# A change to a kernel

A Trainium2 kernel in Tile for eight cores. Each change is traced through the code before it is run; then its result is given, and at the end why.

## The reference

~~~python
import numpy as np
import jax
import jax.numpy as jnp
def _softmax(x, axis=-1):
    return jax.nn.softmax(x, axis=axis)
def _gelu(x):
    return jax.nn.gelu(x, approximate=True)
def _silu(x):
    return jax.nn.silu(x)
def _sigmoid(x):
    return jax.nn.sigmoid(x)
def _layernorm(x, axis=-1, eps=1e-05):
    m = jnp.mean(x, axis=axis, keepdims=True)
    v = jnp.var(x, axis=axis, keepdims=True)
    return (x - m) / jnp.sqrt(v + eps)
def _scatter_add(tgt, idx, src, axis=0):
    return tgt.at[idx].add(src)
def _segment_sum(src, seg, n):
    return jax.ops.segment_sum(src, seg, n)
kernel_name = 'mk_xattn_ffn_d1_seqx_r8_167d5c'
def setup_float32(seed: int=0):
    np.random.seed(seed)
    _w = jnp.asarray
    def _rec_inputs():
        import jax
        import jax.numpy as jnp
        _rk = jax.random.key(0)
        x = 7.22e-05 + 1 * jax.random.normal(jax.random.fold_in(_rk, 1), (32, 128, 128), jnp.float32)
        _lenS = 128 - jax.random.randint(jax.random.fold_in(_rk, 7), (32,), 0, max(1, 128 // 4) + 1, jnp.int32)
        _lenS2 = 128 - jax.random.randint(jax.random.fold_in(_rk, 8), (32,), 0, max(1, 128 // 4) + 1, jnp.int32)
        _ctx_1024P = jax.random.normal(jax.random.fold_in(_rk, 11), (32, 16, 128), jnp.float32)
        _ctx_1024c = jax.random.dirichlet(jax.random.fold_in(_rk, 511), 0.3 * jnp.ones((16,), jnp.float32), (32, 128))
        _ctx_1024t = jnp.einsum('bsk,bkd->bsd', _ctx_1024c, _ctx_1024P)
        _ctx_1024t = _ctx_1024t * jax.lax.rsqrt(jnp.mean(jnp.square(_ctx_1024t)) + 1e-12) * 0.953939
        ctx_1024 = 4.13588e-05 + 0.999923 * (_ctx_1024t + 0.3 * jax.random.normal(jax.random.fold_in(_rk, 611), (32, 128, 128), jnp.float32))
        return (x, ctx_1024)
    x, ctx_1024 = _rec_inputs()
    def _L0_xattn_setup():
        import jax, jax.numpy as jnp
        import numpy as np
        HIDDEN = 128
        HEADS = 16
        HEAD_DIM = HIDDEN // HEADS
        key = jax.random.key(0)
        ks = jax.random.split(key, 12)
        B, S, D = (4, 256, HIDDEN)
        scale = 1.0 / np.sqrt(D)
        inp = {'q': jax.random.normal(ks[0], (B, S, D), jnp.float32), 'k': jax.random.normal(ks[1], (B, S, D), jnp.float32), 'v': jax.random.normal(ks[2], (B, S, D), jnp.float32), 'Wq': jax.random.normal(ks[3], (D, D), jnp.float32) * scale, 'bq': jnp.zeros((D,), jnp.float32), 'Wk': jax.random.normal(ks[4], (D, D), jnp.float32) * scale, 'bk': jnp.zeros((D,), jnp.float32), 'Wv': jax.random.normal(ks[5], (D, D), jnp.float32) * scale, 'bv': jnp.zeros((D,), jnp.float32), 'Wo': jax.random.normal(ks[6], (D, D), jnp.float32) * scale, 'bo': jnp.zeros((D,), jnp.float32)}
        return inp
    _L0_xattn_all = _L0_xattn_setup()
    _L0_xattn_in = {k: v for k, v in _L0_xattn_all.items() if k in ('Wq', 'bq', 'Wk', 'bk', 'Wv', 'bv', 'Wo', 'bo')}
    del _L0_xattn_all
    def _L0_ffn_setup():
        import jax, jax.numpy as jnp
        import numpy as np
        TOP_K = 2
        CAP_FACTOR = 1.25
        MIN_CAPACITY = 4
        key = jax.random.key(0)
        k1, k2, k3, k4 = jax.random.split(key, 4)
        B, T, C, E = (8, 256, 128, 8)
        x = jax.random.normal(k1, (B, T, C), dtype=jnp.float32)
        w_g = jax.random.normal(k2, (E, C), dtype=jnp.float32) * 0.02
        c_fc = jax.random.normal(k3, (E, C, 4 * C), dtype=jnp.float32) * 0.02
        c_proj = jax.random.normal(k4, (E, 4 * C, C), dtype=jnp.float32) * 0.02
        return {'x': x, 'w_g': w_g, 'c_fc': c_fc, 'c_proj': c_proj}
    _L0_ffn_all = _L0_ffn_setup()
    _L0_ffn_in = {k: v for k, v in _L0_ffn_all.items() if k in ('w_g', 'c_fc', 'c_proj')}
    del _L0_ffn_all
    return {'x': x, 'ctx_1024': ctx_1024, 'L0_xattn_Wq': _L0_xattn_in['Wq'], 'L0_xattn_bq': _L0_xattn_in['bq'], 'L0_xattn_Wk': _L0_xattn_in['Wk'], 'L0_xattn_bk': _L0_xattn_in['bk'], 'L0_xattn_Wv': _L0_xattn_in['Wv'], 'L0_xattn_bv': _L0_xattn_in['bv'], 'L0_xattn_Wo': _L0_xattn_in['Wo'], 'L0_xattn_bo': _L0_xattn_in['bo'], 'L0_ffn_w_g': _L0_ffn_in['w_g'], 'L0_ffn_c_fc': _L0_ffn_in['c_fc'], 'L0_ffn_c_proj': _L0_ffn_in['c_proj']}
def reference_float32(x, ctx_1024, L0_xattn_Wq, L0_xattn_bq, L0_xattn_Wk, L0_xattn_bk, L0_xattn_Wv, L0_xattn_bv, L0_xattn_Wo, L0_xattn_bo, L0_ffn_w_g, L0_ffn_c_fc, L0_ffn_c_proj):
    import jax
    import jax.numpy as jnp
    def _L0_xattn_ref(q, k, v, Wq, bq, Wk, bk, Wv, bv, Wo, bo):
        import jax, jax.numpy as jnp
        import numpy as np
        HIDDEN = 128
        HEADS = 16
        HEAD_DIM = HIDDEN // HEADS
        B, S, D = q.shape
        H, Dh = (HEADS, HEAD_DIM)
        Q = q @ Wq + bq
        K = k @ Wk + bk
        V = v @ Wv + bv
        Qh = Q.reshape(B, S, H, Dh).transpose(0, 2, 1, 3)
        Kh = K.reshape(B, S, H, Dh).transpose(0, 2, 1, 3)
        Vh = V.reshape(B, S, H, Dh).transpose(0, 2, 1, 3)
        scores = jnp.einsum('bhqd,bhkd->bhqk', Qh, Kh) / jnp.sqrt(jnp.float32(Dh))
        attn = jax.nn.softmax(scores, axis=-1)
        ctx = jnp.einsum('bhqk,bhkd->bhqd', attn, Vh)
        out = ctx.transpose(0, 2, 1, 3).reshape(B, S, D)
        return out @ Wo + bo
    def _L0_ffn_ref(x, w_g, c_fc, c_proj):
        import jax, jax.numpy as jnp
        import numpy as np
        TOP_K = 2
        CAP_FACTOR = 1.25
        MIN_CAPACITY = 4
        B, T, C = x.shape
        E = w_g.shape[0]
        N = B * T
        capacity = max(MIN_CAPACITY, int(CAP_FACTOR * N * TOP_K / E))
        xf = x.reshape(N, C)
        logits = xf @ w_g.T
        top_logits, top_idx = jax.lax.top_k(logits, TOP_K)
        router_probs = jax.nn.softmax(top_logits, axis=-1)
        oh = jax.nn.one_hot(top_idx, E, dtype=jnp.int32)
        oh_t = oh.transpose(1, 0, 2).reshape(TOP_K * N, E)
        pos = jnp.cumsum(oh_t, axis=0).reshape(TOP_K, N, E).transpose(1, 0, 2)
        rank = jnp.sum((pos - 1) * oh, axis=-1)
        valid = rank < capacity
        probs_masked = router_probs * valid.astype(router_probs.dtype)
        rank_c = jnp.clip(rank, 0, capacity - 1)
        contrib = xf[:, None, :] * valid[..., None].astype(xf.dtype)
        buf = jnp.zeros((E, capacity, C), dtype=xf.dtype).at[top_idx, rank_c].add(contrib)
        h = jnp.einsum('ecd,edf->ecf', buf, c_fc)
        h = jnp.square(jax.nn.relu(h))
        expert_out = jnp.einsum('ecf,efd->ecd', h, c_proj)
        gathered = expert_out[top_idx, rank_c]
        out = jnp.sum(gathered * probs_masked[..., None], axis=1)
        return out.reshape(B, T, C)
    x = x + _L0_xattn_ref(_layernorm(x, axis=-1), ctx_1024, ctx_1024, L0_xattn_Wq, L0_xattn_bq, L0_xattn_Wk, L0_xattn_bk, L0_xattn_Wv, L0_xattn_bv, L0_xattn_Wo, L0_xattn_bo)
    x = x + _L0_ffn_ref(_layernorm(x, axis=-1), L0_ffn_w_g, L0_ffn_c_fc, L0_ffn_c_proj)
    return x
_drawn_inputs = setup_float32
def setup_float32(seed=0):
    import zlib
    import numpy as np
    out = dict(_drawn_inputs(seed))
    spreads = {'L0_xattn_bq': (0.0, 0.346),
     'L0_xattn_bk': (0.0, 0.8),
     'L0_xattn_bv': (0.0, 0.1),
     'L0_xattn_bo': (0.0, 0.1)}
    factors = {'L0_ffn_w_g': 3.722, 'L0_ffn_c_fc': 3.583, 'L0_ffn_c_proj': 3.301}
    for name, (base, spread) in spreads.items():
        noise = np.random.default_rng([zlib.crc32(name.encode()), seed]).standard_normal(out[name].shape)
        drawn = base * np.exp(spread * noise) if base else spread * noise
        out[name] = jnp.asarray(drawn.astype(out[name].dtype))
    for name, factor in factors.items():
        out[name] = (out[name] * factor).astype(out[name].dtype)
    return out
def setup_inputs():
    return {k: jnp.asarray(v).astype(jnp.bfloat16) for k, v in setup_float32(0).items()}
def reference(**inputs):
    out = reference_float32(**{k: v.astype(jnp.float32) for k, v in inputs.items()})
    return jax.tree.map(lambda v: v.astype(jnp.bfloat16), out)
~~~

## The kernel

This version passes the check below. Lines that stand in the diff are not repeated here, as marked.

~~~python
import concourse.bass as bass
import concourse.tile as tile
from concourse import mybir
from concourse.masks import make_identity, make_upper_triangular
F32 = mybir.dt.float32
I32 = mybir.dt.int32
BF = mybir.dt.bfloat16
H = mybir.dt.float16
ALU = mybir.AluOpType
ACTF = mybir.ActivationFunctionType
AX = mybir.AxisListType
ET = mybir.EngineType
NB = 4
E = 8
CAP = 1280.0
GROUPS = [list(range(8))]
RSQ8 = 8.0 ** -0.5
DEN_MAX = 1e30
# ... lines 19 to 39 stand in the diff
    return {"x": (ax, None, None), "ctx_1024": (ax, None, None)}
def kernel(tc, ins, outs):
    nc = tc.nc
    V, S, G, T = nc.vector, nc.scalar, nc.gpsimd, nc.tensor
    out = outs[0][:]
    ins = {k: v[:] for k, v in ins.items()}
    from contextlib import ExitStack
    with ExitStack() as es:
        es.enter_context(tc.manual_schedule(engines={ET.PE, ET.Activation, ET.DVE, ET.Pool}))
        cst = es.enter_context(tc.tile_pool(name="cst", bufs=1))
        wk = es.enter_context(tc.tile_pool(name="wk", bufs=2))
        ffp = es.enter_context(tc.tile_pool(name="ffp", bufs=3))
        ps = es.enter_context(tc.tile_pool(name="ps", bufs=1, space=bass.MemoryType.PSUM))
        def bank(k, dt=F32):
            return ps.tile([128, 512 if dt == F32 else 1024], dt, tag=f"b{k}", bufs=1, name=f"b{k}")
        def big(k):
            return ps.tile([128, 1024], F32, tag=f"big{k}", bufs=1, name=f"big{k}")
        def act_copy(o, i):
            S.activation(out=o, in_=i, func=ACTF.Copy)
        def dve_copy(o, i):
            V.tensor_copy(out=o, in_=i)
        copy = {"A": act_copy, "V": dve_copy}
        x = cst.tile([128, NB, 128], BF, name="x")
        ctx = cst.tile([128, NB, 128], BF, name="ctx")
        xr = ins["x"].rearrange("b s c -> (b s) c").rearrange("(h p i) c -> p h i c", h=2, i=2)
        cr = ins["ctx_1024"].rearrange("b p c -> p b c")
        wts, bia = {}, {}
        def ldw(n, eng):
            t = cst.tile([128, 128], BF, name="w" + n)
            eng.dma_start(out=t[:], in_=ins["L0_xattn_" + n])
            wts[n] = t
        def ldb(n, eng):
            t = cst.tile([128, 1], BF, name="b" + n)
            eng.dma_start(out=t[:], in_=ins["L0_xattn_" + n].rearrange("(p o) -> p o", o=1))
            bia[n] = t
        nc.sync.dma_start(out=x[:, 0:2, :], in_=xr[:, 0, :, :])
        nc.scalar.dma_start(out=ctx[:, 0:2, :], in_=cr[:, 0:2, :])
        ldw("Wk", nc.sync)
        ldw("Wq", nc.scalar)
        nc.sync.dma_start(out=x[:, 2:4, :], in_=xr[:, 1, :, :])
        nc.sync.dma_start(out=ctx[:, 2:4, :], in_=cr[:, 2:4, :])
        ldb("bq", nc.scalar)
        ldw("Wv", nc.sync)
        ldb("bv", nc.sync)
        ldw("Wo", nc.sync)
        bo = cst.tile([128, 128], BF, name="bo")
        nc.sync.dma_start(out=bo[:], in_=ins["L0_xattn_bo"].partition_broadcast(128))
        wg = cst.tile([8, 128], BF, name="wg")
        nc.sync.dma_start(out=wg[:], in_=ins["L0_ffn_w_g"])
        wfc = cst.tile([128, E, 512], BF, name="wfc")
        wpj = cst.tile([128, E, 4, 128], BF, name="wpj")
        for e0 in (0, 4):
            nc.sync.dma_start(out=wfc[:, e0:e0 + 4, :], in_=ins["L0_ffn_c_fc"][e0:e0 + 4].rearrange("e c f -> c e f"))
            nc.sync.dma_start(
                out=wpj[:, e0:e0 + 4, :, :],
                in_=ins["L0_ffn_c_proj"][e0:e0 + 4].rearrange("e (p j) c -> p e j c", j=4),
            )
        jkt = cst.tile([128, 512], BF, name="jkt")
        V.memset(jkt[:], 0.5)
# ... lines 99 to 105 stand in the diff
            V.memset(cmask[:, m, :, m, :], 1.0)
        ident = cst.tile([128, 128], H, name="ident")
        V.tensor_copy(out=ident[:], in_=identb[:])
        vaug = cst.tile([128, NB, 16, 9], BF, name="vaug")
        G.memset(vaug[:], 1.0)
        def flat(ap):
            return ap.rearrange("p b t -> p (b t)")
        hs = [slice(0, 2), slice(2, 4)]
        def persistent(name, shape, dt):
            return cst.tile([128] + shape, dt, name=name)
        ctxT = persistent("ctxT", [NB, 128], BF)
        xn = persistent("xn", [NB, 128], H)
        xnT = persistent("xnT", [NB, 128], H)
# ... lines 119 to 133 stand in the diff
        us = persistent("us", [128], H)
# ... lines 135 to 153 stand in the diff
        def ln_stats(src, key):
            mv = cst.tile([128, 2, 2], F32, name=key + "mv")
            sts = []
            for i in range(2):
                st = cst.tile([128, 6], F32, name=f"{key}st{i}")
                V.bn_stats(out=st[:], in_=src[:, i, :])
                sts.append(st)
            for i in range(2):
                V.bn_aggr(out=mv[:, i, :], in_=sts[i][:])
            rs = cst.tile([128, 2], F32, name=key + "rs")
            V.tensor_scalar_add(out=rs[:], in0=mv[:, :, 1], scalar1=1e-5)
# ... lines 165 to 183 stand in the diff
                V.tensor_scalar(out=dst[:, i, :], in0=src[:, i, :], scalar1=mv[:, i, 0:1], scalar2=rs[:, i:i + 1],
                                op0=ALU.subtract, op1=ALU.mult)
        def transposes(key, k, src, dt):
            t_[key] = pt = bank(k, dt)
            for i in range(2):
                T.transpose(out=pt[:, i * 128:(i + 1) * 128], in_=src[:, i, :], identity=(identb if dt == BF else ident)[:])
        def wkm():
            V.tensor_tensor(out=Wkm[:], in0=wts["Wk"][:].unsqueeze(1).to_broadcast([128, 4, 128]),
                            in1=cmask[:].rearrange("p m j n d -> p m (j n d)"), op=ALU.mult)
        def km(b, k):
            t_[f"km{b}"] = pk = bank(k)
            for m in range(4):
                T.matmul(out=pk[:, m * 128:(m + 1) * 128], lhsT=Wkm[:, m, :], rhs=ctxT[:, b, :], start=True, stop=True)
        def qm(h, k):
            t_[f"qm{h}"] = pq = bank(k)
            T.matmul(out=pq[:, 0:256], lhsT=wts["Wq"][:], rhs=flat(xnT[:, hs[h], :]), start=True, stop=True)
        def qe(h, e):
            o = QT[:, hs[h], :].rearrange("p b (i q) -> p i b q", i=2)
            i = t_[f"qm{h}"][:, 0:256].rearrange("p (i b q) -> p i b q", i=2, b=2)
            if e == "A":
                S.activation(out=o, in_=i, func=ACTF.Identity, bias=bia["bq"][:])
            else:
                V.tensor_scalar(out=o, in0=i, scalar1=bia["bq"][:], scalar2=None, op0=ALU.add)
        def vm(h, k):
            t_[f"vm{h}"] = pv = bank(k)
            for i in range(2):
                T.matmul(out=pv[:, i * 128:(i + 1) * 128], lhsT=ctxT[:, 2 * h + i, :], rhs=wts["Wv"][:], start=True, stop=True)
        def ve(h, e):
            copy[e](vaug[:, hs[h], :, 0:8], t_[f"vm{h}"][:, 0:256].rearrange("p (b h d) -> p b h d", b=2, h=16))
        def sx(b, jp, k):
            if f"E{b}" not in t_:
                t_[f"E{b}"] = wk.tile([128, 16, 128], BF, name="Et", bufs=3)
            s = big(k)
            for m in range(4):
                for j in (2 * jp, 2 * jp + 1):
                    r = slice(32 * j, 32 * j + 32)
                    T.matmul(out=s[:, (j % 2) * 512 + m * 128:(j % 2) * 512 + m * 128 + 128], lhsT=Km[r, b, m, :],
                             rhs=QT[r, b, :], start=True, stop=True)
            S.activation(out=t_[f"E{b}"][:, 8 * jp:8 * jp + 8, :], in_=s[:].rearrange("p (h q) -> p h q", h=8),
                         func=ACTF.Exp, scale=RSQ8)
        def heads(a):
            return a[:, 0:144].rearrange("p (h d) -> p h d", h=16)
        def av(b, k):
            t_[f"av{b}"] = a = bank(k)
            for h in range(16):
                T.matmul(out=heads(a)[:, h, :], lhsT=t_[f"E{b}"][:, h, :], rhs=vaug[:, b, h, :], start=True, stop=True)
        def normalise(a, ri, cn):
            V.reciprocal(out=ri, in_=heads(a)[:, :, 8])
            V.tensor_tensor(out=cn.rearrange("p (h d) -> p h d", h=16), in0=heads(a)[:, :, 0:8],
                            in1=ri.unsqueeze(2).to_broadcast([128, 16, 8]), op=ALU.mult)
        def nr(b):
            t_[f"cn{b}"] = cn = wk.tile([128, 128], H, name="cn")
            normalise(t_[f"av{b}"], ria[:, b, :], cn[:])
        def ct(b, k):
            t_[f"ct{b}"] = p = bank(k, H)
            T.transpose(out=p[:, 0:128], in_=t_[f"cn{b}"][:], identity=ident[:])
        def cte(b):
            V.tensor_scalar(out=cT[:, b // 2, :, b % 2, :], in0=t_[f"ct{b}"][:, 0:128].rearrange("p (i q) -> p i q", i=2),
                            scalar1=bia["bv"][:], scalar2=None, op0=ALU.add)
# ... lines 243 to 289 stand in the diff
            for hb in range(2):
                for i in range(2):
# ... lines 292 to 365 stand in the diff
            Et = wk.tile([128, 16, 128], BF, name="EtS", bufs=1)
            NM = wk.tile([128, 4, 32], H, name="NM", bufs=1)
            mT = wk.tile([128, 128], H, name="mT", bufs=1)
            ri = wk.tile([128, 16], F32, name="riS", bufs=1)
            cn = wk.tile([128, 128], H, name="cnS", bufs=1)
            cTs = wk.tile([128, NB, 128], H, name="cTs", bufs=1)
            Qs = wk.tile([128, 128], H, name="Qs", bufs=1)
            Ks = wk.tile([128, 4, 128], H, name="Ks", bufs=1)
            Vs = wk.tile([128, 16, 9], BF, name="Vs", bufs=1)
            with tc.For_i(0, NB, 1) as b:
                one = bass.ds(b, 1)
                V.tensor_copy(out=Qs[:], in_=QT[:, one, :].rearrange("p o q -> p (o q)"))
                V.tensor_copy(out=Ks[:].rearrange("p m k -> p (m k)"), in_=Km[:, one, :, :].rearrange("p o m k -> p (o m k)"))
                V.tensor_copy(out=Vs[:].rearrange("p h d -> p (h d)"), in_=vaug[:, one, :, :].rearrange("p o h d -> p (o h d)"))
                V.memset(NM[:], 0.0)
                for j in range(4):
                    s = bank(k)
                    r = slice(32 * j, 32 * j + 32)
                    T.matmul(out=s[:], lhsT=Qs[r, :], rhs=Ks[r, :, :].rearrange("p m k -> p (m k)"), start=True, stop=True)
                    V.tensor_reduce(out=NM[:, j, 0:4], in_=s[:].rearrange("p (m k) -> p m k", m=4), axis=AX.X, op=ALU.max,
                                    negate=True)
                mt = bank(k, H)
                T.transpose(out=mt[:, 0:128], in_=NM[:].rearrange("p j m -> p (j m)"), identity=ident[:])
                V.tensor_copy(out=mT[:], in_=mt[:, 0:128])
                for j in range(4):
                    s = bank(k)
                    r = slice(32 * j, 32 * j + 32)
                    for m in range(4):
                        o = s[:, m * 128:m * 128 + 128]
                        T.matmul(out=o, lhsT=Ks[r, m, :], rhs=Qs[r, :], start=True, stop=False)
                        T.matmul(out=o, lhsT=sel[r, m, :], rhs=mT[r, :], start=False, stop=True)
                    S.activation(out=Et[:, 4 * j:4 * j + 4, :], in_=s[:].rearrange("p (h q) -> p h q", h=4), func=ACTF.Exp,
                                 scale=RSQ8)
                a = bank(k)
                for h in range(16):
                    T.matmul(out=heads(a)[:, h, :], lhsT=Et[:, h, :], rhs=Vs[:, h, :], start=True, stop=True)
                normalise(a, ri[:], cn[:])
                c = bank(k, H)
                T.transpose(out=c[:, 0:128], in_=cn[:], identity=ident[:])
                V.tensor_scalar(out=cTs[:, one, :].rearrange("p o q -> p (o q)"), in0=c[:, 0:128], scalar1=bia["bv"][:],
                                scalar2=None, op0=ALU.add)
            for h in range(2):
                V.tensor_copy(out=cT[:, h], in_=cTs[:, hs[h], :].rearrange("p b (i q) -> p i b q", i=2))
                wom(h, k)
# ... lines 410 to 426 stand in the diff
                        T.matmul(out=h[:, j * 256:(j + 1) * 256], lhsT=wfc[:, e, 2 * j2 + j::4], rhs=flat(xn2T[:, hs[hb], :]),
                                 start=True, stop=True)
# ... lines 429 to 434 stand in the diff
            with tc.If(val > 0):
                slow(k)
        def t2e(h, e):
            copy[e](flat(xn2T[:, hs[h], :]), t_[f"t2{h}"][:, 0:256])
        def upper():
# ... lines 440 to 448 stand in the diff
            t_["wgt"] = p = bank(k, BF)
            T.transpose(out=p[:, 0:8], in_=wg[:], identity=identb[0:8, 0:8])
        def keep_warm(k, n):
            p = bank(k)
            for _ in range(n):
                T.matmul(out=p[:, 0:256], lhsT=jkt[:, 0:128], rhs=jkt[:, 0:256], start=True, stop=True)
        tasks = {
            "jk": keep_warm,
            "st": lambda h: ln_stats(x[:, hs[h], :], f"L{h}"),
            "pw": lambda h: ln_pow(f"L{h}"),
            "ap": lambda h: ln_apply(x[:, hs[h], :], xn[:, hs[h], :], f"L{h}"),
            "tc": lambda h, k: transposes(f"tc{h}", k, ctx[:, hs[h], :], BF),
            "tce": lambda h, e: copy[e](flat(ctxT[:, hs[h], :]), t_[f"tc{h}"][:, 0:256]),
            "wkm": wkm, "km": km,
            "kme": lambda b, e: copy[e](Km[:, b].rearrange("p m k -> p (m k)"), t_[f"km{b}"][:]),
# ... lines 464 to 481 stand in the diff
        done = set()
        for item in ORDER.split():
            done.add(item)
            name, *args = item.split(":")
            tasks[name](*[int(a) if a.isdigit() else a for a in args])
~~~

## The check

Each version is built for the chip and then run in the instruction-level simulator with its race detector on. The run must end, and the outputs must be finite and agree with the reference within bounds. A version can fail by a data race, a semaphore race, a deadlock, NaN or inf, wrong values, a read of memory that it has not written, or a refusal by the build. The simulator fills memory that was never written with NaN and refuses most reads of bytes that still belong to an earlier tile. Tile gives a tile its slot at its first write; tiles of one tag take their slots in the order in which the code first writes them, while other ready work may be reordered; a deadlock over slots is found when the kernel is built. The race detector takes semaphore waits and drains, with what follows from them, as order. Queue order serves between TensorE's matmuls and transposes, except in the row-tile case below; on another engine it does not order a compute instruction's write after an earlier compute instruction's read, whatever the distance. It also counts as data races, when nothing orders them, two engines on one PSUM bank and 32-partition quadrant, reads included; two matmuls from different row tiles of one tiling mode into one bank and quadrant; and two Pool instructions in which different Q7 cores both read or both write the same 16 partitions, the cores being counted from each operand's start partition. A wait on an engine's compute instruction covers its earlier compute instructions. Most reads of SBUF or PSUM bytes last written under another tensor's name are refused, padding included.

## Change 1, to the kernel above

~~~diff
--- before.py
+++ after.py
@@ -19,21 +19,20 @@
 NR = 5
 ORDER = """
 jk:3:1 jk:3:3 jk:3:2 st:0 jk:3:1 tc:0:0 wkm jk:3:3 pw:0 tce:0:V st:1 km:0:1
-km:1:2 ap:0 kme:0:A pw:1 tc:1:3 jk:0:1 kme:1:A tx:0:0 tce:1:V vm:0:1 txe:0:V km:3:3
-ap:1 qm:0:2 xb vm:1:0 R qe:0:A ve:0:V kme:3:A ve:1:V sx:0:1:0 ones sx:1:1:1
-upper wgt:2 km:2:1 tx:1:0 wge jk:3:4 txe:1:V pm0 kme:2:V ltri sx:0:0:0 qm:1:3
-jk:0:3 qe:1:V sx:1:0:1 jk:1:5 sel sx:3:1:0 av:0:2 jk:3:1 av:1:0 nr:0 sx:3:0:1 nr:1
-jk:3:1 sx:2:0:0 ct:0:1 jk:2:1 ct:1:3 jk:2:3 cte:0 cte:1 wo:0:2 sx:2:1:1 av:3:0 xe:0
-s2:0 jk:3:4 x1h:0 jk:2:2 av:2:1 nr:3 pw2:0 t2:0:3 nr:2 t2e:0:A ct:3:2 fl
-ct:2:0 ur:2:0 cte:3 lgm:0:3 flm:1 ur:0:1 cte:2 fle rt:0 wo:1:2 jk:1:1 xe:1
-ur:1:0 s2:1 x1h:1 jk:2:1 ur:3:1 jk:2:1 sq:0:V pw2:1 ur:5:0 sq:1:V t2:1:0 jk:2:1
-ur:6:1 t2e:1:V sq:3:V lgm:1:1 rt:1 ur:8:0 sq:2:V ur:7:1 IF:3 jk:1:1 d1 cm:2
-dw:0:0 cme lr:1 cc dw:2:2 lre ex sq:6:P dw:3 d2 ur:4:0 ur:11:1
-gr dw:1 sq:8:P ai:0:3 dw:6:1 sc:0 ur:13:0 ur:9:1 sq:4:V ac:0 sq:5:V sq:7:P
-dw:4:0 sq:13:V ur:10:0 dw:5 sc:1 ur:12:1 sc:2 sq:9:P ac:1 dw:7 sq:10:V ur:15:0
-sc:3 dw:10:2 sq:12:V ur:14:1 sq:11:P ac:2 ac:3 sq:15:V dw:12:0 dw:13 em:0 sq:14:V
-dw:8:1 sc:6 dw:11 dw:9 sc:5 dw:14:3 sc:4 dw:15 ai:1:0 ac:4 sc:7 ac:5
-ac:6 ac:7 em:1
+tc:1:2 km:1:3 ap:0 kme:0:A pw:1 jk:0:1 tx:0:0 kme:1:A vm:0:1 ones txe:0:V upper
+tce:1:A ap:1 qm:0:3 ve:0:A km:2:0 qe:0:A tx:1:2 woc ltri km:3:1 txe:1:A sx:0:1:0
+boc sx:1:1:1 kme:2:V qm:1:3 vm:1:2 xb:1 ve:1:V wgt:0 kme:3:V sx:1:0:0 xb:0 jk:2:4
+wge R qe:1:V sx:0:0:1 sel jk:0:4 sx:2:0:0 av:1:2 jk:3:1 sx:3:0:1 nr:1 av:0:1
+ct:1:0 sx:2:1:0 nr:0 jk:2:3 cte:1 ct:0:3 sx:3:1:1 cte:0 jk:0:3 wo:0:2 jk:3:1 av:2:1
+xe:0 s2:0 t2:0:0 x1h:0 jk:2:1 av:3:3 t2e:0:A nr:2 pw2:0 ur:2:A:0 nr:3 ct:2:2
+lgm:0:0 ur:1:A:1 cte:2 fl ct:3:1 flm:3 cte:3 fle wo:1:2 rt:0 ur:6:A:0 xe:1
+ur:0:A:1 sq:1:P s2:1 t2:1:1 t2e:1:V ur:4:A:0 sq:2:V lgm:1:3 rt:1 ur:5:A:1 x1h:1 dw:2:0
+pw2:1 sq:0:V ur:3:A:0 sq:4:V dw:0:2 IF:1 d1 cm:3 ur:7:A:1 cme lr:3 cc
+sq:6:V ur:11:A:0 dw:4:1 sq:3:V dw:1 sq:7:V go dw:3 sq:5:V ex d2 ur:8:A:1
+ur:12:A:0 sq:11:P gr sc:2 dw:6:3 sc:0 dw:7 sc:1 ur:9:A:1 sc:6 sq:8:V ur:14:A:0
+sq:12:P dw:5 sc:7 sc:3 dw:8:2 sc:4 ur:10:A:1 sc:8 sq:9:P dw:12:3 sc:5 sq:14:V
+ur:15:A:0 sq:10:V ur:13:A:1 dw:14:0 sc:12 em:0 dw:10:1 sq:15:P sc:14 dw:9 sc:10 dw:11
+sq:13:V sc:11 dw:13 sc:9 dw:15 sc:13 sc:15 em:1
 """
 def input_shard_spec():
     ax = ("core_a", "core_b", "hbm")
@@ -99,7 +98,11 @@
         identb = cst.tile([128, 128], BF, name="identb")
         make_identity(nc, identb[:])
         mh = cst.tile([128, 2], F32, name="mh")
+        m1 = cst.tile([128, NB], F32, name="m1")
+        half = cst.tile([16, 128], H, name="half")
         G.memset(mh[:], -0.5)
+        G.memset(m1[:], -1.0)
+        G.memset(half[:], 0.5)
         cmask = cst.tile([128, 4, 4, 4, 8], BF, name="cmask")
         V.memset(cmask[:], 0.0)
         for m in range(4):
@@ -119,15 +122,17 @@
         Km = persistent("Km", [NB, 4, 128], H)
         QT = persistent("QT", [NB, 128], H)
         Wkm = persistent("Wkm", [4, 128], BF)
-        xb = persistent("xb", [NB, 128], F32)
-        x1 = persistent("x1", [NB, 128], F32)
-        x1h = persistent("x1h", [NB, 128], H)
-        xn2 = persistent("xn2", [NB, 128], H)
+        xb = persistent("xb", [NB, 129], F32)
+        xn2 = persistent("xn2", [NB, 129], H)
+        y = persistent("y", [NB, 128], F32)
+        woe = persistent("woe", [129], H)
+        boe = persistent("boe", [129], F32)
         xn2T = persistent("xn2T", [NB, 128], H)
         lg = persistent("lg", [NB, E], F32)
         t8 = persistent("t8", [NB, E], F32)
         cT = persistent("cT", [2, 2, 2, 64], H)
         rs2 = persistent("rs2", [NB], F32)
+        rs4 = persistent("rs4", [NB], F32)
         ria = persistent("ria", [NB, 16], F32)
         ones = persistent("ones", [128], H)
         ut = persistent("ut", [128], H)
@@ -135,19 +140,18 @@
         sel = persistent("sel", [4, 128], H)
         R = persistent("R", [32], F32)
         wgT = persistent("wgT", [8], H)
-        ltc = persistent("ltc", [8, 8], F32)
-        lt = persistent("lt", [8], F32)
-        pm = persistent("pm", [16, 2, 8], F32)
+        ltc = cst.tile([16, 8, 128], H, name="ltc")
+        lt = cst.tile([16, 128], H, name="lt")
         oh = persistent("oh", [NB, 2, E], H)
         w = persistent("w", [NB, E], F32)
         ohf = [oh[:, t].rearrange("p k e -> p (k e)") for t in range(NB)]
-        ec = persistent("ec", [8, 16], F32)
+        ec = cst.tile([16, 16], H, name="ec")
         rk = persistent("rk", [NB, 16], F32)
         wo = persistent("wo", [NB, 2, E], F32)
         dd = persistent("dd", [NB], F32)
         ex = persistent("ex", [NB], F32)
         pp = persistent("pp", [NB, 2], F32)
-        cnt = persistent("cnt", [16], F32)
+        cnt = cst.tile([2, 16], H, name="cnt")
         every = [persistent(f"every{h}", [8, 256], BF) for h in range(2)]
         outv = out.rearrange("b s c -> (b s) c").rearrange("(r h p i) c -> h p r (i c)", r=8, h=2, i=2)
         t_ = {}
@@ -165,19 +169,33 @@
             t_[key] = (mv, rs)
         def ln_pow(key):
             G.tensor_tensor(out=t_[key][1][:], in0=t_[key][1][:], in1=mh[:], op=ALU.pow)
-        def ln2_centre(h):
+        def centre(src, dst):
+            st = cst.tile([128, 6], F32, name=dst.name + "st")
+            mv = cst.tile([128, 2], F32, name=dst.name + "mv")
+            V.bn_stats(out=st[:], in_=src[:])
+            V.bn_aggr(out=mv[:], in_=st[:])
+            V.tensor_scalar(out=dst[:, 0:128], in0=src[:], scalar1=mv[:, 0:1], scalar2=None, op0=ALU.subtract)
+            V.tensor_copy(out=dst[:, 128:129], in_=mv[:, 0:1])
+        def xbias(h):
+            mv = t_[f"L{h}"][0]
+            xh = xb[:, hs[h], 0:128]
+            G.tensor_tensor(out=xh, in0=x[:, hs[h], :], in1=mv[:, :, 0:1].to_broadcast([128, 2, 128]), op=ALU.subtract)
+            G.tensor_tensor(out=xh, in0=xh, in1=boe[:, 0:128].unsqueeze(1).to_broadcast([128, 2, 128]), op=ALU.add)
+            G.tensor_tensor(out=xb[:, hs[h], 128], in0=mv[:, :, 0], in1=boe[:, 128:129].to_broadcast([128, 2]), op=ALU.add)
+        def ln2_stats(h):
             mv = cst.tile([128, 2, 2], F32, name=f"M{h}mv")
             for i in range(2):
                 st = wk.tile([128, 6], F32, name=f"M{i}st")
-                V.bn_stats(out=st[:], in_=x1[:, 2 * h + i, :])
+                V.bn_stats(out=st[:], in_=xn2[:, 2 * h + i, 0:128])
                 V.bn_aggr(out=mv[:, i, :], in_=st[:])
-            for i in range(2):
-                V.tensor_scalar(out=xn2[:, 2 * h + i, :], in0=x1[:, 2 * h + i, :], scalar1=mv[:, i, 0:1], scalar2=None,
-                                op0=ALU.subtract)
             t_[f"M{h}"] = mv
         def ln2_pow(h):
             G.tensor_scalar(out=rs2[:, hs[h]], in0=t_[f"M{h}"][:, :, 1], scalar1=1e-5, scalar2=None, op0=ALU.add)
             G.tensor_tensor(out=rs2[:, hs[h]], in0=rs2[:, hs[h]], in1=mh[:], op=ALU.pow)
+            G.tensor_tensor(out=rs4[:, hs[h]], in0=rs2[:, hs[h]], in1=rs2[:, hs[h]], op=ALU.mult)
+        def y_init(h):
+            G.tensor_tensor(out=y[:, hs[h], :], in0=xn2[:, hs[h], 0:128], in1=xn2[:, hs[h], 128:129].to_broadcast([128, 2, 128]),
+                            op=ALU.add)
         def ln_apply(src, dst, key):
             mv, rs = t_[key]
             for i in range(2):
@@ -243,47 +261,45 @@
         def wom(h, k):
             t_[f"wo{h}"] = po = bank(k)
             for i in range(2):
-                T.matmul(out=po[:, i * 128:(i + 1) * 128], lhsT=cT[:, h, i].rearrange("p b q -> p (b q)"), rhs=wts["Wo"][:],
+                T.matmul(out=po[:, i * 129:(i + 1) * 129], lhsT=cT[:, h, i].rearrange("p b q -> p (b q)"), rhs=woe[:],
                          start=True, stop=True)
         def xe(h):
-            V.tensor_tensor(out=flat(x1[:, hs[h], :]), in0=t_[f"wo{h}"][:, 0:256], in1=flat(xb[:, hs[h], :]), op=ALU.add)
+            V.tensor_tensor(out=flat(xn2[:, hs[h], :]), in0=t_[f"wo{h}"][:, 0:258], in1=flat(xb[:, hs[h], :]), op=ALU.add)
         def lgm(h, k):
             t_[f"lg{h}"] = pl = bank(k)
             for i in range(2):
                 T.matmul(out=pl[:, i * 8:i * 8 + 8], lhsT=xn2T[:, 2 * h + i, :], rhs=wgT[:], start=True, stop=True)
         def rt(h):
             bs = hs[h]
-            V.tensor_copy(out=lg[:, bs, :].rearrange("p b e -> p (b e)"), in_=t_[f"lg{h}"][:, 0:16])
-            for i in range(2):
-                V.max(out=t8[:, 2 * h + i, :], in_=lg[:, 2 * h + i, :])
-            V.tensor_tensor(out=oh[:, bs, 0, :], in0=lg[:, bs, :], in1=t8[:, bs, 0:1].to_broadcast([128, 2, E]), op=ALU.is_equal)
+            lgv = t_[f"lg{h}"][:, 0:16].rearrange("p (i e) -> p i e", i=2)
+            for i in range(2):
+                V.max(out=t8[:, 2 * h + i, :], in_=lgv[:, i, :])
+            V.tensor_tensor(out=oh[:, bs, 0, :], in0=lgv, in1=t8[:, bs, 0:1].to_broadcast([128, 2, E]), op=ALU.is_equal)
             ge = wk.tile([128, 2, E], H, name="ge")
-            V.tensor_tensor(out=ge[:], in0=lg[:, bs, :], in1=t8[:, bs, 1:2].to_broadcast([128, 2, E]), op=ALU.is_ge)
+            V.tensor_tensor(out=ge[:], in0=lgv, in1=t8[:, bs, 1:2].to_broadcast([128, 2, E]), op=ALU.is_ge)
             V.tensor_tensor(out=oh[:, bs, 1, :], in0=ge[:], in1=oh[:, bs, 0, :], op=ALU.subtract)
         def fl():
-            dn = wk.tile([128, NB, 16], F32, name="dn")
-            V.reciprocal(out=dn[:], in_=ria[:])
-            V.tensor_tensor(out=dn[:], in0=dn[:], in1=ria[:], op=ALU.max)
-            mx = wk.tile([128, 1], F32, name="mx")
-            V.tensor_reduce(out=mx[:], in_=dn[:], axis=AX.XY, op=ALU.max)
-            t_["fl"] = f = wk.tile([128, 1], H, name="fl")
-            V.tensor_scalar(out=f[:], in0=mx[:], scalar1=DEN_MAX, scalar2=None, op0=ALU.is_gt)
+            cl = wk.tile([128, NB, 16], F32, name="cl")
+            V.tensor_scalar(out=cl[:], in0=ria[:], scalar1=1e-30, scalar2=DEN_MAX, op0=ALU.max, op1=ALU.min)
+            t_["fl"] = f = wk.tile([128, NB * 16], H, name="fl")
+            V.tensor_tensor(out=f[:], in0=cl[:].rearrange("p b h -> p (b h)"), in1=ria[:].rearrange("p b h -> p (b h)"),
+                            op=ALU.not_equal)
         def flm(k):
             t_["flp"] = pf = bank(k)
-            T.matmul(out=pf[:, 0:1], lhsT=ones[:], rhs=t_["fl"][:], start=True, stop=True)
+            T.matmul(out=pf[:, 0:64], lhsT=ones[:], rhs=t_["fl"][:], start=True, stop=True)
         def fle():
             t_["fi"] = fi = wk.tile([128, 1], I32, name="fi")
-            V.tensor_copy(out=fi[:], in_=t_["flp"][:, 0:1])
+            V.tensor_reduce(out=fi[0:1, :], in_=t_["flp"][0:1, 0:64], axis=AX.X, op=ALU.max)
         def cm(k):
             t_["cm"] = pc = bank(k)
             for t in range(NB):
                 T.matmul(out=pc[:, 0:16], lhsT=ones[:], rhs=ohf[t], start=(t == 0), stop=(t == NB - 1))
         def cme():
-            V.tensor_copy(out=cnt[:], in_=t_["cm"][:, 0:16])
+            V.tensor_copy(out=cnt[:], in_=t_["cm"][0:2, 0:16])
         def cc():
             with tc.collective(replica_groups=GROUPS, shared_outs=[ec[:]], sems=1) as c:
                 (recv,) = c.sems
-                inc = c.remote_dma_broadcast_einops(ec[:], cnt[:], remote_sem=recv, repeat="R p f -> S p R f")
+                inc = c.remote_dma_broadcast_einops(ec[:], cnt[:], remote_sem=recv, repeat="R p f -> S (R p) f")
                 c.wait_inc(recv, inc, acquire=[ec[:]])
         def lr(k):
             t_["lr"] = pr = bank(k)
@@ -292,74 +308,81 @@
                     o = pr[:, (2 * hb + i) * 16:(2 * hb + i) * 16 + 16]
                     mats = [(ones, t) for t in range(2 * hb)] + [(ut, 2 * hb), (ut if i else us, 2 * hb + 1)]
                     for n, (l, t) in enumerate(mats):
-                        T.matmul(out=o, lhsT=l[:], rhs=ohf[t], start=(n == 0), stop=(n == len(mats) - 1))
-        def lre():
-            V.tensor_copy(out=rk[:].rearrange("p b k -> p (b k)"), in_=t_["lr"][:, 0:64])
+                        T.matmul(out=o, lhsT=l[:], rhs=ohf[t], start=(hb + i + n == 0), stop=False,
+                                 skip_group_check=True)
+        def go():
+            pr = t_["lr"]
+            T.matmul(out=pr[:, 0:64], lhsT=lt[:], rhs=ec[:].unsqueeze(1).to_broadcast([16, 4, 16]), start=False, stop=False,
+                     skip_group_check=True)
+            T.matmul(out=pr[:, 0:64].rearrange("p (t k e) -> p t k e", t=4, k=2)[:, :, 1, :], lhsT=half[:],
+                     rhs=ec[:, 0:8].unsqueeze(1).to_broadcast([16, 4, 8]), start=False, stop=True, skip_group_check=True)
         def d1():
-            V.tensor_tensor(out=dd[:], in0=t8[:, :, 1], in1=t8[:, :, 0], op=ALU.subtract)
-            V.tensor_tensor(out=dd[:], in0=dd[:], in1=rs2[:], op=ALU.mult)
+            G.tensor_tensor(out=dd[:], in0=t8[:, :, 1], in1=t8[:, :, 0], op=ALU.subtract)
+            G.tensor_tensor(out=dd[:], in0=dd[:], in1=rs2[:], op=ALU.mult)
         def exq():
             S.activation(out=ex[:], in_=dd[:], func=ACTF.Exp)
         def d2():
-            V.tensor_scalar(out=dd[:], in0=ex[:], scalar1=1.0, scalar2=None, op0=ALU.add)
-            V.tensor_tensor(out=rs2[:], in0=rs2[:], in1=rs2[:], op=ALU.mult)
-            V.reciprocal(out=dd[:], in_=dd[:])
-            V.tensor_tensor(out=pp[:, :, 0], in0=dd[:], in1=rs2[:], op=ALU.mult)
-            V.tensor_tensor(out=pp[:, :, 1], in0=ex[:], in1=pp[:, :, 0], op=ALU.mult)
-            V.tensor_tensor(out=wo[:], in0=oh[:], in1=pp[:].unsqueeze(3).to_broadcast([128, NB, 2, E]), op=ALU.mult)
+            G.tensor_scalar(out=dd[:], in0=ex[:], scalar1=1.0, scalar2=None, op0=ALU.add)
+            G.tensor_tensor(out=dd[:], in0=dd[:], in1=m1[:], op=ALU.pow)
+            G.tensor_tensor(out=pp[:, :, 0], in0=dd[:], in1=rs4[:], op=ALU.mult)
+            G.tensor_tensor(out=pp[:, :, 1], in0=ex[:], in1=pp[:, :, 0], op=ALU.mult)
+            G.tensor_tensor(out=wo[:], in0=oh[:], in1=pp[:].unsqueeze(3).to_broadcast([128, NB, 2, E]), op=ALU.mult)
         def gr():
-            V.tensor_tensor(out=pm[:, :, 0, :], in0=ec[:].rearrange("p r k -> p k r"),
-                            in1=lt[:].unsqueeze(1).to_broadcast([128, 16, 8]), op=ALU.mult)
-            V.tensor_copy(out=pm[:, 8:16, 1, :], in_=ec[:, :, 0:8].rearrange("p r k -> p k r"))
-            off = wk.tile([128, 16], F32, name="off")
-            V.tensor_reduce(out=off[:], in_=pm[:], axis=AX.XY, op=ALU.add)
-            V.tensor_tensor(out=rk[:], in0=rk[:], in1=off[:].unsqueeze(1).to_broadcast([128, NB, 16]), op=ALU.add)
-            V.scalar_tensor_tensor(out=rk[:], in0=rk[:], scalar=CAP, in1=wo[:].rearrange("p b k e -> p b (k e)"),
-                                   op0=ALU.is_le, op1=ALU.mult)
+            V.scalar_tensor_tensor(out=rk[:].rearrange("p b k -> p (b k)"), in0=t_["lr"][:, 0:64], scalar=CAP,
+                                   in1=wo[:].rearrange("p b k e -> p (b k e)"), op0=ALU.is_le, op1=ALU.mult)
             V.tensor_tensor(out=w[:], in0=rk[:, :, 0:8], in1=rk[:, :, 8:16], op=ALU.add)
-        A, rs_, yds, scs, accs = {}, {}, {}, {}, {}
-        ups, sqs = [], []
-        def ur(u, k):
-            hb, e = divmod(u, 8)
+        A, rs_, yds = {}, {}, {}
+        ups, sqs, dws, free = [], [], [], list(range(NR))
+        left = [8, 8]
+        mine = {}
+        def ur(u, e, k):
+            hb, x_ = divmod(u, 8)
             h = big(k)
             for j in range(4):
-                T.matmul(out=h[:, j * 256:(j + 1) * 256], lhsT=wfc[:, e, j::4], rhs=flat(xn2T[:, hs[hb], :]),
+                T.matmul(out=h[:, j * 256:(j + 1) * 256], lhsT=wfc[:, x_, j::4], rhs=flat(xn2T[:, hs[hb], :]),
                          start=True, stop=True)
-            rs_[u] = r = ffp.tile([128, 1024], BF, name=f"r{u % NR}", bufs=1)
             ups.append(u)
-            S.activation(out=r[:], in_=h[:], func=ACTF.Relu)
+            if e == "A":
+                n = free.pop(0)
+                rs_[u] = (n, ffp.tile([128, 1024], BF, name=f"r{n}", bufs=1))
+                S.activation(out=rs_[u][1][:], in_=h[:], func=ACTF.Relu)
+            else:
+                A[u] = a = cst.tile([128, 4, 256], BF, name=f"A{u}")
+                sqs.append(u)
+                V.scalar_tensor_tensor(out=a[:].rearrange("p j t -> p (j t)"), in0=h[:], scalar=0.0, in1=h[:], op0=ALU.max,
+                                       op1=ALU.mult)
         def sq(u, e):
             A[u] = a = cst.tile([128, 4, 256], BF, name=f"A{u}")
             sqs.append(u)
-            {"V": V, "P": G}[e].tensor_tensor(out=a[:].rearrange("p j t -> p (j t)"), in0=rs_[u][:], in1=rs_[u][:], op=ALU.mult)
+            n, r = rs_[u]
+            free.append(n)
+            {"V": V, "P": G}[e].tensor_tensor(out=a[:].rearrange("p j t -> p (j t)"), in0=r[:], in1=r[:], op=ALU.mult)
+        def down(u):
+            for i in range(2):
+                c0 = ((u % 2) * 2 + i) * 128
+                for j in range(4):
+                    T.matmul(out=yds[u // 2][:, c0:c0 + 128], lhsT=A[u][:, j, i * 128:(i + 1) * 128], rhs=wpj[:, u % 8, j, :],
+                             start=(j == 0), stop=(j == 3))
         def dw(u, k=None):
-            hb, e = divmod(u, 8)
             if u % 2 == 0:
                 yds[u // 2] = bank(k)
-            yd = yds[u // 2]
-            for i in range(2):
-                c0 = ((e % 2) * 2 + i) * 128
-                for j in range(4):
-                    T.matmul(out=yd[:, c0:c0 + 128], lhsT=A[u][:, j, i * 128:(i + 1) * 128], rhs=wpj[:, e, j, :], start=(j == 0), stop=(j == 3))
-        def sc(p):
-            hb, q = divmod(p, 4)
-            scs[p] = s = ffp.tile([128, 2, 2, 128], BF, name="sc", bufs=8)
-            V.tensor_tensor(out=s[:], in0=yds[p][:].rearrange("p (e b c) -> p e b c", e=2, b=2),
-                            in1=w[:, hs[hb], 2 * q:2 * q + 2].rearrange("p b e -> p e b").unsqueeze(3).to_broadcast([128, 2, 2, 128]),
-                            op=ALU.mult)
-        def ai(hb, k):
-            accs[hb] = acc = bank(k)
-            T.matmul(out=acc[:, 0:256], lhsT=ident[:], rhs=flat(x1h[:, hs[hb], :]), start=True, stop=False, skip_group_check=True)
-        def ac(p):
-            for z in range(2):
-                T.matmul(out=accs[p // 4][:, 0:256], lhsT=identb[:], rhs=scs[p][:, z].rearrange("p b c -> p (b c)"),
-                         start=False, stop=(p % 4 == 3 and z == 1), skip_group_check=True)
+            dws.append(u)
+            down(u)
+        def sc(u):
+            hb, e = divmod(u, 8)
+            left[hb] -= 1
+            if not left[hb]:
+                mine[hb] = cst.tile([128, 256], BF, name=f"mine{hb}")
+            for i in range(2):
+                t = 2 * hb + i
+                c0 = ((u % 2) * 2 + i) * 128
+                V.scalar_tensor_tensor(out=y[:, t, :] if left[hb] else mine[hb][:, i * 128:(i + 1) * 128],
+                                       in0=yds[u // 2][:, c0:c0 + 128], scalar=w[:, t, e:e + 1], in1=y[:, t, :], op0=ALU.mult,
+                                       op1=ALU.add)
         def em(hb):
-            mine = cst.tile([128, 256], BF, name=f"mine{hb}")
-            S.activation(out=mine[:], in_=accs[hb][:, 0:256], func=ACTF.Copy)
             with tc.collective(replica_groups=GROUPS, shared_outs=[every[hb][:]], sems=1) as c:
                 (recv,) = c.sems
-                inc = c.remote_dma_broadcast_einops(every[hb][:], mine[:], remote_sem=recv, repeat="R p f -> S p R f")
+                inc = c.remote_dma_broadcast_einops(every[hb][:], mine[hb][:], remote_sem=recv, repeat="R p f -> S p R f")
                 c.wait_inc(recv, inc, acquire=[every[hb][:]])
             nc.sync.dma_start(out=outv[hb], in_=every[hb][:])
         def slow(k):
@@ -410,17 +433,17 @@
                 xe(h)
                 if f"rt:{h}" not in done:
                     continue
-                ln2_centre(h)
+                ln2_stats(h)
                 ln2_pow(h)
-                V.tensor_copy(out=x1h[:, hs[h], :], in_=x1[:, hs[h], :])
-                transposes("St", k, xn2[:, hs[h], :], H)
+                y_init(h)
+                transposes("St", k, xn2[:, hs[h], 0:128], H)
                 V.tensor_copy(out=flat(xn2T[:, hs[h], :]), in_=t_["St"][:, 0:256])
                 lgm(h, k)
                 rt(h)
             rS = wk.tile([128, 1024], BF, name="rS", bufs=1)
             for u in ups:
                 hb, e = divmod(u, 8)
-                r = rS if u in sqs else rs_[u]
+                r = rS if u in sqs else rs_[u][1]
                 for j2 in range(2):
                     h = bank(k)
                     for j in range(2):
@@ -429,6 +452,8 @@
                     S.activation(out=r[:, j2 * 512:(j2 + 1) * 512], in_=h[:], func=ACTF.Relu)
                 if u in sqs:
                     V.tensor_tensor(out=A[u][:].rearrange("p j t -> p (j t)"), in0=r[:], in1=r[:], op=ALU.mult)
+            for u in dws:
+                down(u)
         def fallback(k):
             val = nc.values_load(t_["fi"][0:1, 0:1], engines=(ET.PE, ET.DVE, ET.Activation, ET.Pool, ET.SP), min_val=0, max_val=128,
                                  skip_runtime_bounds_check_because="a count of at most 128 partitions, only compared")
@@ -440,9 +465,9 @@
             make_upper_triangular(nc, ut[:], val=1.0, diag=True)
             make_upper_triangular(nc, us[:], val=1.0, diag=False)
         def ltri():
-            G.memset(ltc[:], 1.0)
-            G.affine_select(out=ltc[:], in_=ltc[:], pattern=[[1, 8], [-1, 8]], compare_op=ALU.is_gt, fill=0.0, base=0,
-                            channel_multiplier=0)
+            G.memset(ltc[:], 0.5)
+            G.affine_select(out=ltc[:], in_=ltc[:], pattern=[[2, 8], [0, 128]], compare_op=ALU.is_gt, fill=0.0, base=0,
+                            channel_multiplier=-1)
             pid = nc.gpsimd.partition_id()
             G.tensor_copy(out=lt[:], in_=ltc[:, bass.ds(pid, 1), :].rearrange("p o r -> p (o r)"))
         def wgt(k):
@@ -464,18 +489,17 @@
             "tx": lambda h, k: transposes(f"tx{h}", k, xn[:, hs[h], :], H),
             "txe": lambda h, e: copy[e](flat(xnT[:, hs[h], :]), t_[f"tx{h}"][:, 0:256]),
             "qm": qm, "qe": qe, "vm": vm, "ve": ve, "sx": sx, "av": av, "nr": nr, "ct": ct, "cte": cte, "wo": wom, "xe": xe,
-            "s2": ln2_centre, "pw2": ln2_pow,
-            "x1h": lambda h: G.tensor_copy(out=x1h[:, hs[h], :], in_=x1[:, hs[h], :]),
-            "t2": lambda h, k: transposes(f"t2{h}", k, xn2[:, hs[h], :], H),
+            "s2": ln2_stats, "pw2": ln2_pow,
+            "x1h": y_init,
+            "t2": lambda h, k: transposes(f"t2{h}", k, xn2[:, hs[h], 0:128], H),
             "t2e": t2e, "lgm": lgm, "rt": rt, "fl": fl, "flm": flm, "fle": fle, "IF": fallback,
-            "cm": cm, "cme": cme, "cc": cc, "lr": lr, "lre": lre, "d1": d1, "ex": exq, "d2": d2, "gr": gr,
-            "ur": ur, "sq": sq, "dw": dw, "sc": sc, "ai": ai, "ac": ac, "em": em,
-            "xb": lambda: G.tensor_tensor(out=xb[:], in0=x[:], in1=bo[:].unsqueeze(1).to_broadcast([128, NB, 128]), op=ALU.add),
+            "cm": cm, "cme": cme, "cc": cc, "lr": lr, "go": go, "d1": d1, "ex": exq, "d2": d2, "gr": gr,
+            "ur": ur, "sq": sq, "dw": dw, "sc": sc, "em": em,
+            "xb": xbias, "woc": lambda: centre(wts["Wo"], woe), "boc": lambda: centre(bo, boe),
             "ones": lambda: G.memset(ones[:], 1.0),
             "upper": upper, "ltri": ltri,
             "R": lambda: V.tensor_reduce(out=R[:], in_=identb[:].rearrange("p (j m) -> p m j", j=4), axis=AX.X, op=ALU.add),
             "sel": lambda: G.tensor_copy(out=sel[:], in_=R[:, 0:4].unsqueeze(2).to_broadcast([128, 4, 128])),
-            "pm0": lambda: G.memset(pm[:], 0.0),
             "wgt": wgt,
             "wge": lambda: V.tensor_copy(out=wgT[:], in_=t_["wgt"][:, 0:8]),
         }
~~~

### Trace

1. Hunks in order.
- `ORDER`: new schedule; adds `woc`, `boc`, `xb:h`, `go`; drops `pm0`, `lre`, `ai`, `ac`; `ur` gains an engine argument; `sc` runs per unit.
- Constants: `m1` [128,4] = -1 and `half` [16,128] = 0.5, Pool memsets.
- Persistents: `xb`, `xn2` become 129 wide; new `y`, `woe`, `boe`, `rs4`; `ltc`, `lt`, `ec` on 16 partitions, `cnt` [2,16], all fp16.
- `centre`, `xbias`, `ln2_stats`, `y_init`: centring moves into Wo and the biases.
- `wom`/`xe`: 129-column outputs, 258 columns read. `rt` reads PSUM directly. `fl`/`flm`/`fle`: 64-column flag, reduced into int32.
- `cme`/`cc`: two count rows a core, gathered to 16 partitions.
- `lr`/`go`/`gr`: one open accumulation in the `lr` bank; `d1`, `d2` move to Pool.
- `ur`/`sq`/`dw`/`sc`/`em`: free list of `r` tags, vector accumulation into `y`, `mine`.
- `slow`: renamed calls, replays `down(u)`. `ltri`: new pattern.

2. Centring. `woe[:,0:128]` is Wo minus its row mean, and column 128 holds that mean. So `cT.T @ woe` is the attention output centred per token, with its mean in column 128. `xb` holds x − mean + centred bo, and column 128 holds mean(x) + mean(bo). `xe` then writes the centred x1 and its mean; `y_init` adds them back. `mv` of `L{h}` survives `ln_pow`, which alters only `rs`. The order is `boc`, `xb:1`, `xb:0`, then `xe:0`, and `woc` precedes `wo:0:2`. 258 fp32 fit one bank, and `lhsT` fp16 meets `woe` fp16. The algebra holds.

3. Do the 129-wide fp16 rows break alignment? Row t of `xn2` starts at byte 258·t: 0, 258, 516, 774. The Trainium skill, "SBUF — State Buffer", asks for a start at a multiple of the element size, which is 2 here. The transpose output at `i*128`, 128 elements, is an aligned even run. All 258 elements per half are written by `xe`, so no unwritten column is read.

4. Flags of `lr`. The bank is `lr:3`, and `start=(hb + i + n == 0)` is true only for the first matmul. The Trainium skill, "PSUM — Partial Sum Buffer", states that this clears the bits over the bank, and that later matmuls overwrite where the bit is clear and add where it is set. Columns 0:16 take start, then add. Columns 16:32, 32:48 and 48:64 are each overwritten by their first matmul and added to afterwards. `go` adds on 0:64, all set. Is there another start in b3 before `gr`? Between `lr:3` and `gr` stand `dw:4:1`, `dw:1` (b2), `dw:3` (b0) and `ur` on big tiles. `dw:6:3` follows `gr`. `cm:3` is read by `cme` before `lr:3` takes the slot. Nothing clears the group.

5. Cross-core offsets. `ec` row 2R+p is the count of core R. The select keeps 0.5 where 2r − partition > 0. For r=0 no row is kept; for r=3, rows 0 to 5; for r=7, rows 0 to 13. Two rows times 0.5 count each earlier core once. `half` adds the global k=0 totals onto the k=1 columns through a strided output, on bits already set. A core has 512 tokens, so counts up to 512 are exact in fp16, and sums are fp32. An inclusive rank `is_le` 1280 matches rank < 1280. The 16-row contraction is a different tiling mode from the 128-row matmuls, and both `go` matmuls sit at row tile 0. The Trainium skill does not say how `"S (R p) f"` lowers with two partitions; this stays a build risk.

6. Bank lifetimes, b0 to b3.
- b0: `t2:0:0`, `t2e:0`, `lgm:0:0`, `rt:0`, `dw:2:0`, `dw:3`, `sc:2`, `sc:3`, `dw:14:0`.
- b1: `ct:3:1`, `cte:3`, `t2:1:1`, `t2e:1`, `IF:1`, `dw:4:1`, `dw:5`, `sc:4`, `sc:5`, `dw:10:1`, then `sc:10`, `dw:11`, `sc:11`.
- b2: `wo:1:2`, `xe:1`, `dw:0:2`, `dw:1`, `sc:0`, `sc:1`, `dw:8:2`, `sc:8`, `dw:9`, `sc:9`.
- b3: `flm:3`, `fle`, `lgm:1:3`, `rt:1`, `cm`, `lr`, `gr`, `dw:6:3`, `dw:7`, `sc:6`, `sc:7`, `dw:12:3`, `sc:12`, `dw:13`, `sc:13`.
Earlier, `km:2:0` is read by `kme:2` before `wgt:0`; `km:3:1` by `kme:3` before `av:0:1`; `av:1:2` by `nr:1` before `jk:2:3`. Each reader precedes the next allocation, so no slot cycle forms.

7. Shared `yds` banks. `dw:9` writes b2 after `sc:8` read it. Tile serialises two engines on one bank of a tensor. The start of `dw:9` clears bits, not data, and each four-matmul group finishes before the next begins. `IF:1` replays `down(2)` and `down(0)` into b0 and b2, tiles still live, while the slow path itself uses b1.

8. Free list, NR=5. `ur` 2,1,6,0 take r0 to r3; `sq:1` frees r1; `ur:4` takes r4; `sq:2` frees r0; `ur:5` r1; `sq:0` frees r3; `ur:3` r0; `sq:4` frees r4. At `IF` the unsquared units 6, 5, 3 hold r2, r1, r0, all live. Then `ur:7` r3, `ur:11` r4, `ur:8` r2, `ur:12` r0, `ur:9` r3, `ur:14` r1, `ur:10` r4, `ur:15` r2, `ur:13` r0. Each follows the `sq` that freed it, and the list never empties. Every `dw:u` follows `sq:u`. The `else` branch with two PSUM inputs is never emitted, since every `ur` passes "A".

9. `sc`. Half 0 runs 2,0,1,6,7,3,4,5; `left` reaches 0 at `sc:5`, which writes `mine[0]` before `em:0`. Half 1 ends at `sc:15`, before `em:1`. `gr` precedes the first `sc`. One tensor input is in PSUM; `w` is an fp32 pointer scalar. `y` is written by `x1h:0` and `x1h:1` first.

10. Pool work. `d1`, `d2`, `xbias` and `y_init` read only SBUF and span 128 partitions from partition 0, so each core keeps its own 16. `ltri` spans partitions 0 to 15 only. `pow` with −1 acts on 1+ex in (1,2]. `rs4` = rs2², which compensates relu² of the unscaled input; `d1` follows `pw2:1` and uses `rs2` unsquared. Top-k order is unchanged by a positive scale.

11. Flag. With finite `ria` inside the clamp, `not_equal` gives 0 and the branch is skipped. `fle` writes `fi[0:1]`, the only element loaded. The reduce is a max, not a sum, into int32; the reduce in `slow` already narrows its output. `lg`, `rk` leftovers: `lg` is never touched, and `rk` is written by `gr` before its read.

12. Weighing. No fault follows from the printed lines. The riskiest new access is the accumulation of `go` into the `lr` bank, closed by `start=(hb + i + n == 0)` and by `dw:6:3` standing after `gr`. Remaining risks are a build refusal of the two-partition broadcast or the int32 reduce, and fp16 rounding of `xn2` and `woe` flipping a near-tied route. The forecast is a pass.

Verdict before the run: it passes the check (chance of passing: 72 in 100).

### Result

The version passed the check.

## Why change 1 passed

A near version gave wrong values:

~~~text
AssertionError: relative error 3.786355e-02 > 2e-2
assert 0.037863545215044106 < 0.02
~~~

From that version to this one:

~~~diff
--- before.py
+++ after.py
@@ -309,5 +309,5 @@
                     mats = [(ones, t) for t in range(2 * hb)] + [(ut, 2 * hb), (ut if i else us, 2 * hb + 1)]
                     for n, (l, t) in enumerate(mats):
-                        T.matmul(out=o, lhsT=l[:], rhs=ohf[t], start=(n == 0), stop=False,
+                        T.matmul(out=o, lhsT=l[:], rhs=ohf[t], start=(hb + i + n == 0), stop=False,
                                  skip_group_check=True)
         def go():
~~~

The weakest place is the PSUM bank of `lr`, where four rank groups (columns 0:16, 16:32, 32:48, 48:64) stay open until `go` adds the cross-core offsets with `start=False`. The rule comes from the Trainium skill, "PSUM — Partial Sum Buffer": a matmul with the start flag clears the written-bits of the whole bank on its quadrants but not the data, and a later matmul without it overwrites where the bit is clear and adds where it is set. `start=(hb + i + n == 0)` gives a single start, so all 64 columns carry set bits when `go` runs.

The near version has `start=(n == 0)`, so each group clears the bits of the groups before it, and only columns 48:64 stay set. The first `go` matmul then overwrites columns 0:48 with the offset of earlier cores, and the local ranks of three of the four token tiles are lost. `is_le` against `CAP` then likely keeps tokens that the reference drops, which fits the finite error 3.786355e-02 > 2e-2; the message names no instruction. In the kernel before the change, `start=(n == 0)` was safe because every group was complete before the next start and `lre` only copied the data out. Behaviour on the chip: not run.

The trace in hindsight. The forecast was right. Step 4 decided it: it named `start=(hb + i + n == 0)` and checked that no other start reaches b3 before `gr`. One remark is true but weak: step 11 says "the reduce in `slow` already narrows its output" in support of the int32 reduce. That reduce does narrow fp32 into `NM`, which is fp16, but this is no precedent for an int32 output. The pass settles, for the build and the simulator only, the two-partition `"S (R p) f"` broadcast, the int32 reduce and the fp16 rounding of `xn2` and `woe`. Step 5 rightly left the broadcast lowering open. Step 11 assumed finite `ria`, and the replay of step 7 lies in a branch that was likely never taken.

To carry over. When a change leaves several column groups of one PSUM bank open for a later accumulating matmul, check that only the first matmul issued in that bank has the start flag and that no other start reaches the bank before the last add.
